# A change to a kernel

A Trainium2 kernel in Tile for eight cores. Each change is traced through the code before it is run; then its result is given, and at the end why.

## The inputs

From the reference program:

~~~python
kernel_name = 'mk_seq_preln_d1_jaxref_r8_8ba3ef'
~~~

The reference program's inputs, by name, type and shape, before any split over the cores:

~~~text
L0_attn_x: bfloat16 [4, 1024, 128]
L0_attn_Wq: bfloat16 [128, 128]
L0_attn_bq: bfloat16 [128]
L0_attn_Wk: bfloat16 [128, 128]
L0_attn_bk: bfloat16 [128]
L0_attn_Wv: bfloat16 [128, 128]
L0_attn_bv: bfloat16 [128]
L0_attn_Wo: bfloat16 [128, 128]
L0_attn_bo: bfloat16 [128]
L0_ffn_Wg: bfloat16 [128, 8]
L0_ffn_Ws1: bfloat16 [128, 256]
L0_ffn_Ws3: bfloat16 [128, 256]
L0_ffn_Ws2: bfloat16 [256, 128]
L0_ffn_We1: bfloat16 [8, 128, 256]
L0_ffn_We3: bfloat16 [8, 128, 256]
L0_ffn_We2: bfloat16 [8, 256, 128]
~~~

## The kernel

This version passes the check below.

~~~python
from contextlib import ExitStack
import ml_dtypes
import numpy as np
from concourse import bass, mybir
BF = mybir.dt.bfloat16
FH = mybir.dt.float16
F32 = mybir.dt.float32
ACT = mybir.ActivationFunctionType
ALU = mybir.AluOpType
ENG = mybir.EngineType
EPS = 1e-5
H, NS = 16, 4
MASKED = -60000.0
SCALE = 1.0 / float(np.sqrt(8.0))
def input_shard_spec():
    return {"L0_attn_x": (("core_a", "core_b"), None, None)}
def kernel(tc, ins, outs):
    nc = tc.nc
    out = outs[0]
    x = ins["L0_attn_x"]
    par = nc.gpsimd.partition_id() & 1
    par_pe = {}
    k = np.arange(128)[:, None]
    i = np.arange(64)[None, :]
    masks = np.stack([np.where(k <= 2 * i + p, 0.0, MASKED) for p in range(2)], 0).astype(np.float16)
    mask_d = nc.inline_tensor(masks, name="causal_masks")
    hm = np.zeros((128, H, 128), np.float16)
    for h in range(H):
        hm[8 * h : 8 * h + 8, h, :] = 1.0
    hm_d = nc.inline_tensor(hm, name="head_masks")
    eyes = np.stack([np.eye(128, dtype=ml_dtypes.bfloat16).view(np.float16), np.eye(128, dtype=np.float16)], 1)
    id_d = nc.inline_tensor(eyes, name="idents_bf_fh")
    sel = np.zeros((8, 8, 128), np.float16)
    for e in range(8):
        sel[e, e, :] = 1.0
    sel_d = nc.inline_tensor(sel, name="expert_sel")
    with ExitStack() as st:
        cp = st.enter_context(tc.sbuf_pool(name="const", bufs=1))
        wk = st.enter_context(tc.sbuf_pool(name="work", bufs=2))
        pp = st.enter_context(tc.sbuf_pool(name="probs", bufs=8))
        sm = st.enter_context(tc.sbuf_pool(name="small", bufs=4))
        ff = st.enter_context(tc.sbuf_pool(name="ffn", bufs=4))
        psS = st.enter_context(tc.psum_pool(name="psS", bufs=2))
        psA = st.enter_context(tc.psum_pool(name="psA", bufs=1))
        fb = st.enter_context(tc.sbuf_pool(name="ffnb", bufs=18))
        tl = st.enter_context(tc.sbuf_pool(name="tail", bufs=10))
        psH = st.enter_context(tc.psum_pool(name="psH", bufs=2))
        x_sb = cp.tile([128, 8, 128], BF, name="x_sb")
        xv = x[0].rearrange("(s p) d -> p s d", p=128)
        idents = cp.tile([128, 2, 128], FH, name="idents")
        ident, idh = idents[:, 0, :].bitcast(BF), idents[:, 1, :]
        wraw = cp.tile([128, 4, 128], BF, name="wraw")
        bqk = cp.tile([128, 2], BF, name="bqk")
        hmask = cp.tile([128, H, 128], FH, name="hmask")
        bvo = cp.tile([128, 2, 128], BF, name="bvo")
        cmask = cp.tile([128, 64], FH, name="cmask")
        xq = cp.tile([128, NS, 128], BF, name="xq")
        wg = cp.tile([128, 8], BF, name="wg")
        esel = cp.tile([8, 8, 128], FH, name="esel")
        w1 = cp.tile([128, 9, 256], BF, name="w1")
        w3 = cp.tile([128, 9, 256], BF, name="w3")
        w2 = cp.tile([128, 9, 2, 128], BF, name="w2")
        def attn_in(nm):
            return ins["L0_attn_" + nm]
        def ffn_in(nm):
            return ins["L0_ffn_" + nm]
        nc.sync.dma_start(out=x_sb[:, 0:2, :], in_=xv[:, 0:2, :])
        nc.scalar.dma_start(out=idents[:], in_=id_d[:, :, :])
        nc.sync.dma_start(out=wraw[:, 0, :], in_=attn_in("Wq")[:, :])
        nc.scalar.dma_start(out=wraw[:, 1, :], in_=attn_in("Wk")[:, :])
        nc.sync.dma_start(out=hmask[:, 0:8, :], in_=hm_d[:, 0:8, :])
        nc.sync.dma_start(out=bqk[:, 0:1], in_=attn_in("bq")[:, None])
        nc.sync.dma_start(out=bqk[:, 1:2], in_=attn_in("bk")[:, None])
        nc.gpsimd.dma_start(out=cmask[:], in_=mask_d[bass.ds(par, 1), :, :].rearrange("o k i -> (o k) i"))
        nc.sync.dma_start(out=x_sb[:, 2:4, :], in_=xv[:, 2:4, :])
        nc.sync.dma_start(out=wraw[:, 2, :], in_=attn_in("Wv")[:, :])
        nc.sync.dma_start(out=bvo[:, 0, :], in_=attn_in("bv")[None, :].to_broadcast([128, 128]))
        nc.sync.dma_start(out=hmask[:, 8:16, :], in_=hm_d[:, 8:16, :])
        nc.sync.dma_start(out=x_sb[:, 4:8, :], in_=xv[:, 4:8, :])
        nc.sync.dma_start(out=wraw[:, 3, :], in_=attn_in("Wo")[:, :])
        nc.sync.dma_start(out=bvo[:, 1, :], in_=attn_in("bo")[None, :].to_broadcast([128, 128]))
        nc.gpsimd.dma_start(
            out=xq[:], in_=x[0].rearrange("(j p t) d -> p j t d", p=128, t=2)[:, :, bass.ds(par, 1), :].rearrange("p j t d -> p j (t d)")
        )
        nc.sync.dma_start(out=wg[:], in_=ffn_in("Wg")[:, :])
        nc.sync.dma_start(out=esel[:], in_=sel_d[:, :, :])
        nc.sync.dma_start(out=w1[:, 8, :], in_=ffn_in("Ws1")[:, :])
        nc.sync.dma_start(out=w3[:, 8, :], in_=ffn_in("Ws3")[:, :])
        nc.sync.dma_start(out=w2[:, 8], in_=ffn_in("Ws2").rearrange("(c f) d -> f c d", f=128))
        nc.sync.dma_start(out=w1[:, 0:8, :], in_=ffn_in("We1").rearrange("e d f -> d e f"))
        nc.sync.dma_start(out=w3[:, 0:8, :], in_=ffn_in("We3").rearrange("e d f -> d e f"))
        for c in range(2):
            nc.sync.dma_start(out=w2[:, 0:8, c, :], in_=ffn_in("We2").rearrange("e (c f) d -> c f e d", f=128)[c])
        nhalf = cp.tile([128, 8], F32, name="nhalf")
        vaug = cp.tile([128, 8, H, 9], BF, name="vaug")
        bqkf = cp.tile([128, 2], F32, name="bqkf")
        idf = cp.tile([128, 128], F32, name="idf")
        wT = cp.tile([128, 3, 128], BF, name="wT")
        woT = cp.tile([128, 128], F32, name="woT")
        epst = cp.tile([128, 1], F32, name="epst")
        xn = cp.tile([128, 8, 128], FH, name="xn")
        xT = cp.tile([128, 8, 128], FH, name="xT")
        kT = cp.tile([128, 8, 128], FH, name="kT")
        qm = [cp.tile([128, H, 128], FH, name=f"qm{j}") for j in range(NS)]
        mv = cp.tile([128, 8, 2], F32, name="mv")
        rstd = cp.tile([128, 8], F32, name="rstd")
        xb = cp.tile([128, NS, 128], F32, name="xb")
        osb = [cp.tile([128, 128], BF, name=f"osb{j}") for j in range(NS)]
        every = [cp.tile([128, 8, 128], BF, name=f"every{j}") for j in range(NS)]
        xTq = xT[:].rearrange("p s t -> p (s t)").rearrange("p (j i t) -> p j i t", j=NS, t=2)
        sched = tc.manual_schedule(engines={ENG.PE, ENG.Activation, ENG.DVE, ENG.Pool})
        st.enter_context(sched)
        qs = {}
        def bn(src, mvt):
            stt = sm.tile([128, 6], F32, name="bnst")
            nc.vector.bn_stats(stt[:], src)
            nc.vector.bn_aggr(mvt, stt[:])
        def p_stats(j):
            stt = sm.tile([128, 2, 6], F32, name="bnst2")
            for n in range(2):
                nc.vector.bn_stats(stt[:, n, :], x_sb[:, 2 * j + n, :])
            for n in range(2):
                nc.vector.bn_aggr(mv[:, 2 * j + n, :], stt[:, n, :])
        def p_rstd_pool(j):
            sl = slice(2 * j, 2 * j + 2)
            ve = sm.tile([128, 2], F32, name="ve")
            nc.vector.tensor_scalar_add(ve[:], mv[:, sl, 1], EPS)
            nc.gpsimd.tensor_tensor(rstd[:, sl], ve[:], nhalf[:, 0:2], ALU.pow)
        def p_xn(j, eng):
            for s in (2 * j, 2 * j + 1):
                eng.tensor_scalar(xn[:, s, :], x_sb[:, s, :], mv[:, s, 0:1], rstd[:, s : s + 1], ALU.subtract, ALU.mult)
        def p_xT_mm(j):
            pt = psH.tile([128, 2, 128], FH, tag="hg", name="pt")
            for s in (2 * j, 2 * j + 1):
                nc.tensor.transpose(pt[:, s - 2 * j, :], xn[:, s, :], idh)
            return pt
        def p_xT_cp(j, pt):
            nc.vector.tensor_copy(xT[:, 2 * j : 2 * j + 2, :], pt[:])
        def p_qk_mm(j):
            pk = psH.tile([128, 512], F32, tag="hg", name="pk")
            nc.tensor.matmul(pk[:, 0:128], wT[:, 0, :], xTq[:, j, :, bass.ds(par_pe[0], 1)], start=True, stop=True)
            nc.tensor.matmul(pk[:, 256:512], wT[:, 1, :], xT[:, 2 * j : 2 * j + 2, :], start=True, stop=True)
            return pk
        def p_qk_cp(j, pk):
            q = wk.tile([128, 128], FH, name="q")
            qs[j] = q
            nc.vector.tensor_scalar_add(q[:], pk[:, 0:128], bqkf[:, 0:1])
            kp = pk[:, 256:512].rearrange("p (s t) -> p s t", s=2)
            kt = kT[:, 2 * j : 2 * j + 2, :]
            if j == 0:
                nc.scalar.activation(kt, kp, ACT.Identity, bias=bqkf[:, 1:2])
            else:
                nc.vector.tensor_scalar_add(kt, kp, bqkf[:, 1:2])
        def p_qm(j, eng, h0, n):
            eng.tensor_tensor(qm[j][:, h0 : h0 + n, :], qs[j][:].unsqueeze(1).to_broadcast([128, n, 128]), hmask[:, h0 : h0 + n, :], ALU.mult)
        def p_v_mm(j):
            pv_ = psH.tile([128, 2, 128], F32, tag="hg", name="pvp")
            for s in (2 * j, 2 * j + 1):
                nc.tensor.matmul(pv_[:, s - 2 * j, :], xT[:, s, :], wT[:, 2, :], start=True, stop=True)
            return pv_
        def p_v_cp(j, pv_):
            for s in (2 * j, 2 * j + 1):
                nc.vector.tensor_tensor(
                    vaug[:, s, :, 0:8],
                    pv_[:, s - 2 * j, :].rearrange("p (h d) -> p h d", h=H),
                    bvo[:, 0, :].rearrange("p (h d) -> p h d", h=H),
                    ALU.add,
                )
        def p_wT_mm(n):
            pw = psH.tile([128, 128], BF, tag="hg", name="pw")
            nc.tensor.transpose(pw[:], wraw[:, n, :], ident)
            return pw
        def p_wT_cp(n, pw):
            nc.vector.tensor_copy(woT[:] if n == 3 else wT[:, n, :], pw[:])
        units = []
        for j in range(NS):
            order = [2 * j, 2 * j + 1] + list(range(2 * j))
            for kb in order:
                if kb == 2 * j + 1:
                    units.append((j, kb, list(range(16)), 64))
                else:
                    units.append((j, kb, list(range(8)), 0))
                    units.append((j, kb, list(range(8, 16)), 0))
        n_u = len(units)
        s_tiles, p_tiles, pv_t = {}, {}, {}
        last_of = {j: max(u for u in range(n_u) if units[u][0] == j) for j in range(NS)}
        pv_left = {j: sum(len(un[2]) for un in units if un[0] == j) for j in range(NS)}
        pv_first = {j: True for j in range(NS)}
        def e_qk(u):
            j, kb, heads, c0 = units[u]
            n = len(heads)
            s = psS.tile([128, 1024], F32, tag="S", name="S")
            s_tiles[u] = s
            for g in range(2):
                hs = heads[g * n // 2 : (g + 1) * n // 2]
                m = kb >= 2 * j
                nc.tensor.matmul(
                    s[:, 512 * g : 512 * (g + 1)], kT[:, kb, :], qm[j][:, hs[0] : hs[-1] + 1, c0:128], start=True, stop=not m
                )
                if m:
                    sv = s[:, 512 * g : 512 * (g + 1)].rearrange("p (h q) -> p h q", h=n // 2)[:, :, 0:64]
                    nc.tensor.matmul(sv, idh, cmask[:].unsqueeze(1).to_broadcast([128, n // 2, 64]), start=False, stop=True)
        def e_exp(u):
            j, kb, heads, c0 = units[u]
            n, w = len(heads), 128 - c0
            p = pp.tile([128, n, w], BF, tag="P", name="P")
            p_tiles[u] = p
            nc.scalar.activation(p[:], s_tiles.pop(u)[:].rearrange("p (h q) -> p h q", h=n), ACT.Exp, scale=SCALE)
        def e_pv(u):
            j, kb, heads, c0 = units[u]
            if j not in pv_t:
                pv_t[j] = psA.tile([128, H, 9], F32, tag="pv", name="pv")
            p = p_tiles.pop(u)
            for a, h in enumerate(heads):
                pv_left[j] -= 1
                nc.tensor.matmul(
                    pv_t[j][c0:128, h, :], p[:, a, :], vaug[:, kb, h, :], start=pv_first[j], stop=pv_left[j] == 0, skip_group_check=True
                )
                pv_first[j] = False
        x1s, x2Ts, ys = {}, {}, {}
        def misc(shape, dt, name):
            return psA.tile(shape, dt, tag="misc", name=name)
        attn = {}
        def normalise(j):
            pv = pv_t[j]
            rl = sm.tile([128, H], F32, name="rl")
            a = wk.tile([128, H, 8], F32, name="a")
            attn[j] = a
            return [
                lambda: nc.vector.reciprocal(rl[:], pv[:, :, 8]),
                lambda: nc.vector.tensor_tensor(a[:], pv[:, :, 0:8], rl[:].unsqueeze(2).to_broadcast([128, H, 8]), ALU.mult),
            ]
        def g_post(j):
            a = attn[j]
            yield []
            pt = misc([128, 128], F32, "pat")
            nc.tensor.transpose(pt[:], a[:].rearrange("p h d -> p (h d)"), idf[:])
            yield None
            aT = wk.tile([128, 128], F32, name="aT")
            yield [lambda: nc.vector.tensor_copy(aT[:], pt[:])]
            po = misc([128, 128], F32, "po")
            nc.tensor.matmul(po[:], aT[:], woT[:], start=True, stop=True)
            yield None
            x1 = wk.tile([128, 128], F32, name="x1")
            x1s[j] = x1
            mv2 = sm.tile([128, 2], F32, name="mv2")
            stt = sm.tile([128, 6], F32, name="bnst")
            ve = sm.tile([128, 1], F32, name="ve2")
            yield [
                lambda: nc.vector.tensor_tensor(x1[:], po[:], xb[:, j, :], ALU.add),
                lambda: nc.vector.bn_stats(stt[:], x1[:]),
                lambda: nc.vector.bn_aggr(mv2[:], stt[:]),
                lambda: nc.vector.tensor_scalar_add(ve[:], mv2[:, 1:2], EPS),
            ]
            r2 = sm.tile([128, 1], F32, name="r2")
            nc.gpsimd.tensor_tensor(r2[:], ve[:], nhalf[:, 0:1], ALU.pow)
            yield None
            xn2 = wk.tile([128, 128], FH, name="xn2")
            yield [lambda: nc.vector.tensor_scalar(xn2[:], x1[:], mv2[:, 0:1], r2[:], ALU.subtract, ALU.mult)]
            pt2 = misc([128, 128], FH, "pt2")
            nc.tensor.transpose(pt2[:], xn2[:], idh)
            yield None
            x2T = wk.tile([128, 9, 128], FH, name="x2T")
            x2Ts[j] = x2T
            yield [lambda: nc.vector.tensor_copy(x2T[:, 8, :], pt2[:])]
            pg = misc([128, 8], F32, "pg")
            pgs[j] = pg
            nc.tensor.matmul(pg[:], x2T[:, 8, :], wg[:], start=True, stop=True)
            yield None
        pgs, ths = {}, {}
        def e_gate(j):
            ths[j] = sm.tile([128, 8], F32, name="th")
            nc.scalar.activation(ths[j][:], pgs.pop(j)[:], ACT.Tanh, scale=0.5)
        def topk(th):
            g = sm.tile([128, 8], F32, name="g")
            m8 = sm.tile([128, 8], F32, name="m8")
            den = sm.tile([128, 1], F32, name="den")
            rest = sm.tile([128, 8], F32, name="rest")
            rden = sm.tile([128, 1], F32, name="rden")
            seln = sm.tile([128, 8], F32, name="seln")
            wgt = sm.tile([128, 8], FH, name="wgt")
            return wgt, [
                lambda: nc.vector.tensor_scalar(g[:], th[:], 0.5, 0.5, ALU.mult, ALU.add),
                lambda: nc.vector.max(m8[:], g[:]),
                lambda: nc.vector.memset(m8[:, 2:8], -1.0),
                lambda: nc.vector.tensor_tensor(den[:], m8[:, 0:1], m8[:, 1:2], ALU.add),
                lambda: nc.vector.match_replace(rest[:], m8[:], g[:], 0.0),
                lambda: nc.vector.reciprocal(rden[:], den[:]),
                lambda: nc.vector.tensor_tensor(seln[:], g[:], rest[:], ALU.subtract),
                lambda: nc.vector.tensor_scalar(wgt[:], seln[:], rden[:], None, ALU.mult),
            ]
        def g_route(j):
            wgt, ops = topk(ths[j])
            yield ops
            pwt = misc([8, 128], FH, "pwt")
            nc.tensor.transpose(pwt[:], wgt[:], idh)
            yield None
            wgT = sm.tile([8, 128], FH, name="wgT")
            yield [lambda: nc.vector.tensor_copy(wgT[:], pwt[:])]
            x2T = x2Ts[j]
            for c in range(2):
                pb = misc([128, 4, 128], F32, "pb")
                for e in range(4):
                    nc.tensor.matmul(pb[:, e, :], esel[:, 4 * c + e, :], wgT[:], start=True, stop=True)
                yield None
                yield [
                    lambda pb=pb, c=c: nc.vector.tensor_tensor(
                        x2T[:, 4 * c : 4 * c + 4, :], pb[:], x2T[:, 8, :].unsqueeze(1).to_broadcast([128, 4, 128]), ALU.mult
                    )
                ]
                todo.extend((j, e) for e in range(4 * c, 4 * c + 4))
            yield None
        def run(gen):
            for r in gen:
                for op in r or ():
                    op()
        def mm_h(o, j, e):
            for f in range(2):
                nc.tensor.matmul(o[:, f, :], w1[:, e, 128 * f : 128 * f + 128], x2Ts[j][:, 8, :], start=True, stop=True)
        def mm_g(o, j, e):
            for f in range(2):
                nc.tensor.matmul(o[:, f, :], w3[:, e, 128 * f : 128 * f + 128], x2Ts[j][:, e, :], start=True, stop=True)
        def mm_y(j, b, e, first, last):
            for f in range(2):
                nc.tensor.matmul(ys[j][:], b[:, f, :], w2[:, e, f, :], start=first and f == 0, stop=last and f == 1)
        ORDER = (8, 0, 1, 2, 3, 4, 5, 6, 7)
        prods = {}
        y_done = []
        def f_mm(j, e):
            hg = psH.tile([128, 2, 2, 128], F32, tag="hg", name="hg")
            mm_h(hg[:, 0], j, e)
            mm_g(hg[:, 1], j, e)
            return hg
        def f_tanh(hg):
            t = ff.tile([128, 2, 128], BF, name="t")
            nc.scalar.activation(t[:], hg[:, 0], ACT.Tanh, scale=0.5)
            return t
        def f_prod(j, e, hg, t):
            a = ff.tile([128, 2, 128], BF, name="fa")
            b = fb.tile([128, 2, 128], BF, name="fb")
            prods[j, e] = b[:]
            return [
                lambda: nc.vector.scalar_tensor_tensor(a[:], t[:], 1.0, hg[:, 0], ALU.add, ALU.mult),
                lambda: nc.vector.tensor_tensor(b[:], a[:], hg[:, 1], ALU.mult),
            ]
        def y_part(last):
            return (8, 0, 1, 2, 3) if last == 3 else (4, 5, 6, 7)
        def y_begin(j, last):
            ys[j] = misc([128, 128], F32, "y")
            es = y_part(last)
            for e in es:
                mm_y(j, prods[j, e], e, e == es[0], e == es[-1])
        def y_end(j, last):
            nxt = osb[j] if last == 7 else wk.tile([128, 128], F32, name="x1y")
            nc.vector.scalar_tensor_tensor(nxt[:], ys[j][:], 1.0 / 6.0, x1s[j][:], ALU.mult, ALU.add)
            x1s[j] = nxt
            y_done.append((j, last))
        def e_out(j, k):
            nc.vector.scalar_tensor_tensor(osb[j][:], ys[j][:], k, x1s[j][:], ALU.mult, ALU.add)
        def wide_h(s, j, es):
            for n, e in enumerate(es):
                mm_h(s[:, n], j, e)
        def wide_g(s, j, es):
            for n, e in enumerate(es):
                mm_g(s[:, n], j, e)
        def wide_silu(h, es):
            a = tl.tile([128, len(es), 2, 128], BF, tag="tsilu", name="tsilu")
            nc.scalar.activation(a[:], h[:, 0 : len(es)], ACT.Silu)
            return a
        def wide_prod(a, g, j, es, k):
            b = tl.tile([128, len(es), 2, 128], BF, tag="tprod", name="tprod")
            nc.vector.scalar_tensor_tensor(b[:], a[:], k, g[:, 0 : len(es)], ALU.mult, ALU.mult)
            for n, e in enumerate(es):
                prods[j, e] = b[:, n]
        def wide_tile():
            s = psS.tile([128, 2, 2, 2, 128], F32, tag="S", name="S")
            return s[:, 0], s[:, 1]
        def tail(j, jp, left):
            jobs = [left[n : n + 2] for n in range(0, len(left), 2)]
            for op in normalise(j):
                op()
            post = g_post(j)
            def stage():
                for op in next(post):
                    op()
                next(post)
            def job(es):
                h, g = wide_tile()
                wide_h(h, jp, es)
                wide_g(g, jp, es)
                return es, g, wide_silu(h, es)
            def job_end(es, g, a):
                wide_prod(a, g, jp, es, 2.0)
            stage()
            live = [job(es) for es in jobs[:2]]
            stage()
            stage()
            for jb in live:
                job_end(*jb)
            live = [job(es) for es in jobs[2:4]]
            stage()
            for jb in live[:1]:
                job_end(*jb)
            stage()
            for jb in live[1:]:
                job_end(*jb)
            assert len(jobs) <= 4 and left[-1] == 7
            rest = [e for e in ORDER if e in (4, 5, 6, 7) or (jp, 3) not in y_done]
            e_gate(j)
            hg = psH.tile([128, 2, 1, 2, 128], F32, tag="hg", name="hg8")
            mm_h(hg[:, 0, 0], j, 8)
            mm_g(hg[:, 1, 0], j, 8)
            pairs = [[0, 1], [2, 3], [4, 5], [6, 7]]
            silu = [None] * 4
            h_t, g_t = [None] * 4, [None] * 4
            a8 = wide_silu(hg[:, 0], [8])
            for n in range(2):
                h_t[n], g_t[n] = wide_tile()
                wide_h(h_t[n], j, pairs[n])
                silu[n] = wide_silu(h_t[n], pairs[n])
            route = g_route(j)
            for op in next(route):
                op()
            next(route)
            ys[jp] = psA.tile([128, 128], F32, tag="pv", name="y_prev")
            for e in rest:
                mm_y(jp, prods[jp, e], e, e == rest[0], e == 7)
            wide_prod(a8, hg[:, 1], j, [8], 1.0)
            run(route)
            e_out(jp, 1.0 / 6.0)
            send(jp)
            h_t[2] = psA.tile([128, 2, 2, 128], F32, tag="pv", name="h45")[:]
            wide_h(h_t[2], j, pairs[2])
            silu[2] = wide_silu(h_t[2], pairs[2])
            ys[j] = misc([128, 128], F32, "y")
            mm_y(j, prods[j, 8], 8, True, False)
            for n in range(4):
                if n == 2:
                    g_t[2] = psH.tile([128, 2, 2, 128], F32, tag="hg", name="g45")[:]
                wide_g(g_t[n], j, pairs[n])
                wide_prod(silu[n], g_t[n], j, pairs[n], 1.0)
                if n == 0:
                    h_t[3], g_t[3] = wide_tile()
                    wide_h(h_t[3], j, pairs[3])
                    silu[3] = wide_silu(h_t[3], pairs[3])
                if n > 0:
                    for e in pairs[n - 1]:
                        mm_y(j, prods[j, e], e, False, False)
            for e in pairs[3]:
                mm_y(j, prods[j, e], e, False, e == 7)
            e_out(j, 1.0 / 3.0)
        ov = out.rearrange("b (j p t) d -> j p b t d", j=NS, t=2)
        def send(j):
            inc = cc.remote_dma_broadcast_einops(every[j][:], osb[j][:], remote_sem=cc.sems[j], repeat="R p f -> S p R f")
            cc.wait_inc(cc.sems[j], inc, acquire=[every[j][:]])
            nc.sync.dma_start(out=ov[j], in_=every[j][:].rearrange("p (b t) d -> p b t d", t=2))
        cc = st.enter_context(tc.collective(replica_groups=[list(range(8))], shared_outs=[e[:] for e in every], sems=NS))
        warm = cp.tile([128, 512], FH, name="warm")
        nc.vector.memset(warm[:], 0.0)
        nc.vector.memset(epst[:], EPS)
        nc.gpsimd.memset(nhalf[:], -0.5)
        nc.gpsimd.memset(vaug[:, :, :, 8:9], 1.0)
        nc.gpsimd.tensor_copy(idf[:], ident)
        wps = psA.tile([128, 512], F32, tag="misc", name="wps")
        def warm_up(n, w=512):
            for _ in range(n):
                nc.tensor.matmul(wps[:, 0:w], warm[:, 0:128], warm[:, 0:w], start=True, stop=True)
        warm_up(4)
        par_pe[0] = nc.tensor.partition_id() & 1
        warm_up(1)
        p_stats(0)
        sd = sm.tile([128, 2], F32, name="sd")
        nc.scalar.activation(sd[:], mv[:, 0:2, 1], ACT.Sqrt, bias=epst[:])
        nc.vector.reciprocal(rstd[:, 0:2], sd[:])
        pw = psH.tile([128, 2, 128], BF, tag="hg", name="pwqk")
        for n in range(2):
            nc.tensor.transpose(pw[:, n, :], wraw[:, n, :], ident)
            warm_up(3, 128)
        nc.scalar.copy(wT[:, 0:2, :], pw[:])
        nc.scalar.preload_act_table(ACT.Exp)
        p_xn(0, nc.vector)
        pt = p_xT_mm(0)
        warm_up(4, 128)
        p_xT_cp(0, pt)
        p_stats(1)
        p_rstd_pool(1)
        nc.vector.tensor_copy(bqkf[:], bqk[:])
        pk = p_qk_mm(0)
        warm_up(4)
        p_qk_cp(0, pk)
        p_qm(0, nc.vector, 0, 4)
        p_qm(0, nc.vector, 4, 4)
        e_qk(0)
        p_qm(0, nc.vector, 8, 8)
        p_xn(1, nc.vector)
        e_qk(1)
        pw = p_wT_mm(2)
        pt = p_xT_mm(1)
        p_wT_cp(2, pw)
        p_xT_cp(1, pt)
        pk = p_qk_mm(1)
        pvp = p_v_mm(0)
        p_qk_cp(1, pk)
        p_qm(1, nc.vector, 0, 4)
        p_qm(1, nc.vector, 4, 4)
        p_v_cp(0, pvp)
        def g_prologue():
            p_stats(2)
            p_rstd_pool(2)
            yield [lambda: p_qm(1, nc.vector, 8, 8)]
            pw = p_wT_mm(3)
            yield None
            yield [lambda: p_wT_cp(3, pw), lambda: p_xn(2, nc.vector)]
            pvp = p_v_mm(1)
            nc.gpsimd.tensor_tensor(xb[:], xq[:], bvo[:, 1, :].unsqueeze(1).to_broadcast([128, NS, 128]), ALU.add)
            yield None
            yield [lambda: p_v_cp(1, pvp)]
            pt = p_xT_mm(2)
            yield None
            yield [lambda: p_xT_cp(2, pt), lambda: p_stats(3), lambda: p_rstd_pool(3)]
            pk = p_qk_mm(2)
            yield None
            yield [lambda: p_qk_cp(2, pk)]
            p_qm(2, nc.gpsimd, 0, 4)
            pvp = p_v_mm(2)
            yield None
            p_qm(2, nc.gpsimd, 4, 4)
            yield [lambda: p_v_cp(2, pvp), lambda: p_xn(3, nc.vector)]
            pt = p_xT_mm(3)
            yield None
            p_qm(2, nc.gpsimd, 8, 4)
            yield [lambda: p_xT_cp(3, pt)]
            pk = p_qk_mm(3)
            yield None
            p_qm(2, nc.gpsimd, 12, 4)
            yield [lambda: p_qk_cp(3, pk)]
            pvp = p_v_mm(3)
            yield None
            yield [lambda: p_v_cp(3, pvp)]
            for g in range(0, H, 4):
                p_qm(3, nc.gpsimd, g, 4)
                yield None
                yield []
            yield None
        todo = []
        def g_slot_post(j):
            yield from g_post(j)
            todo.append((j, 8))
            yield from g_route(j)
        def resume(queue):
            while queue:
                r = next(queue[0], "end")
                if r != "end":
                    return r
                queue.pop(0)
            return None
        def weave(streams):
            streams = [list(x) for x in streams if x]
            while streams:
                for x in streams:
                    x.pop(0)()
                streams = [x for x in streams if x]
        pros, posts = [g_prologue()], []
        pend_pv, flight, cooked, y_jobs, y_live, phase = [], [], [], [], None, "dve"
        for u in range(n_u):
            e_exp(u)
            ready = cooked
            cooked = [(j, e, hg, f_tanh(hg)) for j, e, hg in flight]
            for j in list(pgs):
                e_gate(j)
            if 2 <= u + 1 < n_u:
                e_qk(u + 1)
            fresh = any(w >= 0 and units[w][0] != units[u][0] for w in (u - 1, u - 2))
            pend_pv.append((u + (2 if fresh or u < 8 else 1), u))
            streams = []
            for dl, v in sorted(pend_pv):
                if dl <= u:
                    e_pv(v)
                    pend_pv.remove((dl, v))
                    if pv_left[units[v][0]] == 0 and units[v][0] < NS - 1:
                        streams.append(normalise(units[v][0]))
                        posts.append(g_slot_post(units[v][0]))
            if y_live:
                streams.append([lambda: y_end(*y_live)])
            if phase == "dve" and posts:
                streams.append(resume(posts))
                phase = "pe" if posts else "dve"
            done = []
            for j, e, hg, t in ready:
                streams.append(f_prod(j, e, hg, t))
                if e in (3, 7):
                    done.append((j, e))
            streams.append(resume(pros))
            weave(streams)
            if y_live and y_live[1] == 7:
                send(y_live[0])
            y_live = None
            if y_jobs:
                y_live = y_jobs.pop(0)
                y_begin(*y_live)
            elif phase == "pe":
                resume(posts)
                phase = "dve"
            resume(pros)
            y_jobs.extend(done)
            flight = []
            if todo and u < n_u - 2:
                j, e = todo.pop(0)
                flight.append((j, e, f_mm(j, e)))
        nc.scalar.preload_act_table_set("silu_and_others")
        for dl, v in sorted(pend_pv):
            e_pv(v)
        assert not flight
        for j, e, hg, t in cooked:
            for op in f_prod(j, e, hg, t):
                op()
        if y_live:
            y_end(*y_live)
        assert not posts and all(j == NS - 2 for j, e in todo), (len(posts), y_jobs, todo)
        tail(NS - 1, NS - 2, [e for j, e in todo])
        send(NS - 1)
~~~

## The check

Each version is built for the chip and then run in the instruction-level simulator with its race detector on. The run must end, and the outputs must be finite and agree with the reference within bounds. A version can fail by a data race, a semaphore race, a deadlock, NaN or inf, wrong values, a read of memory that it has not written, or a refusal by the build. The simulator fills memory that was never written with NaN and refuses most reads of bytes that still belong to an earlier tile. Tile gives a tile its slot at its first write; tiles of one tag take their slots in the order in which the code first writes them, while other ready work may be reordered; a deadlock over slots is found when the kernel is built.

## Change 1, to the kernel above

~~~diff
--- before.py
+++ after.py
@@ -147,7 +147,7 @@
             nc.vector.tensor_scalar_add(q[:], pk[:, 0:128], bqkf[:, 0:1])
             kp = pk[:, 256:512].rearrange("p (s t) -> p s t", s=2)
             kt = kT[:, 2 * j : 2 * j + 2, :]
-            if j == 0:
+            if j < 2:
                 nc.scalar.activation(kt, kp, ACT.Identity, bias=bqkf[:, 1:2])
             else:
                 nc.vector.tensor_scalar_add(kt, kp, bqkf[:, 1:2])
@@ -232,12 +232,12 @@
             ]
         def g_post(j):
             a = attn[j]
-            yield []
-            pt = misc([128, 128], F32, "pat")
-            nc.tensor.transpose(pt[:], a[:].rearrange("p h d -> p (h d)"), idf[:])
-            yield None
             aT = wk.tile([128, 128], F32, name="aT")
-            yield [lambda: nc.vector.tensor_copy(aT[:], pt[:])]
+            pt = []
+            def tr_a():
+                pt.append(misc([128, 128], F32, "pat"))
+                nc.tensor.transpose(pt[0][:], a[:].rearrange("p h d -> p (h d)"), idf[:])
+            yield [tr_a, lambda: nc.vector.tensor_copy(aT[:], pt[0][:])]
             po = misc([128, 128], F32, "po")
             nc.tensor.matmul(po[:], aT[:], woT[:], start=True, stop=True)
             yield None
@@ -256,13 +256,17 @@
             nc.gpsimd.tensor_tensor(r2[:], ve[:], nhalf[:, 0:1], ALU.pow)
             yield None
             xn2 = wk.tile([128, 128], FH, name="xn2")
-            yield [lambda: nc.vector.tensor_scalar(xn2[:], x1[:], mv2[:, 0:1], r2[:], ALU.subtract, ALU.mult)]
-            pt2 = misc([128, 128], FH, "pt2")
-            nc.tensor.transpose(pt2[:], xn2[:], idh)
-            yield None
             x2T = wk.tile([128, 9, 128], FH, name="x2T")
             x2Ts[j] = x2T
-            yield [lambda: nc.vector.tensor_copy(x2T[:, 8, :], pt2[:])]
+            pt2 = []
+            def tr_x():
+                pt2.append(misc([128, 128], FH, "pt2"))
+                nc.tensor.transpose(pt2[0][:], xn2[:], idh)
+            yield [
+                lambda: nc.vector.tensor_scalar(xn2[:], x1[:], mv2[:, 0:1], r2[:], ALU.subtract, ALU.mult),
+                tr_x,
+                lambda: nc.vector.tensor_copy(x2T[:, 8, :], pt2[0][:]),
+            ]
             pg = misc([128, 8], F32, "pg")
             pgs[j] = pg
             nc.tensor.matmul(pg[:], x2T[:, 8, :], wg[:], start=True, stop=True)
@@ -271,14 +275,14 @@
         def e_gate(j):
             ths[j] = sm.tile([128, 8], F32, name="th")
             nc.scalar.activation(ths[j][:], pgs.pop(j)[:], ACT.Tanh, scale=0.5)
-        def topk(th):
+        def topk(th, dt):
             g = sm.tile([128, 8], F32, name="g")
             m8 = sm.tile([128, 8], F32, name="m8")
             den = sm.tile([128, 1], F32, name="den")
             rest = sm.tile([128, 8], F32, name="rest")
             rden = sm.tile([128, 1], F32, name="rden")
             seln = sm.tile([128, 8], F32, name="seln")
-            wgt = sm.tile([128, 8], FH, name="wgt")
+            wgt = sm.tile([128, 8], dt, name="wgt")
             return wgt, [
                 lambda: nc.vector.tensor_scalar(g[:], th[:], 0.5, 0.5, ALU.mult, ALU.add),
                 lambda: nc.vector.max(m8[:], g[:]),
@@ -290,8 +294,10 @@
                 lambda: nc.vector.tensor_scalar(wgt[:], seln[:], rden[:], None, ALU.mult),
             ]
         def g_route(j):
-            wgt, ops = topk(ths[j])
-            yield ops
+            wgt, ops = topk(ths[j], FH)
+            yield ops[:4]
+            yield None
+            yield ops[4:]
             pwt = misc([8, 128], FH, "pwt")
             nc.tensor.transpose(pwt[:], wgt[:], idh)
             yield None
@@ -377,6 +383,8 @@
             return s[:, 0], s[:, 1]
         def tail(j, jp, left):
             jobs = [left[n : n + 2] for n in range(0, len(left), 2)]
+            assert len(jobs) <= 4 and left[-1] == 7
+            live, rest = [], [e for e in ORDER if e in (4, 5, 6, 7) or (jp, 3) not in y_done]
             for op in normalise(j):
                 op()
             post = g_post(j)
@@ -384,71 +392,97 @@
                 for op in next(post):
                     op()
                 next(post)
-            def job(es):
-                h, g = wide_tile()
-                wide_h(h, jp, es)
-                wide_g(g, jp, es)
-                return es, g, wide_silu(h, es)
-            def job_end(es, g, a):
-                wide_prod(a, g, jp, es, 2.0)
+            def job():
+                if jobs:
+                    es = jobs.pop(0)
+                    h, g = wide_tile()
+                    wide_h(h, jp, es)
+                    wide_g(g, jp, es)
+                    live.append((es, g, wide_silu(h, es)))
+            def job_end():
+                if live:
+                    es, g, a = live.pop(0)
+                    wide_prod(a, g, jp, es, 2.0)
             stage()
-            live = [job(es) for es in jobs[:2]]
+            job()
+            job()
             stage()
+            job_end()
+            job()
             stage()
-            for jb in live:
-                job_end(*jb)
-            live = [job(es) for es in jobs[2:4]]
-            stage()
-            for jb in live[:1]:
-                job_end(*jb)
-            stage()
-            for jb in live[1:]:
-                job_end(*jb)
-            assert len(jobs) <= 4 and left[-1] == 7
-            rest = [e for e in ORDER if e in (4, 5, 6, 7) or (jp, 3) not in y_done]
+            job_end()
             e_gate(j)
-            hg = psH.tile([128, 2, 1, 2, 128], F32, tag="hg", name="hg8")
-            mm_h(hg[:, 0, 0], j, 8)
-            mm_g(hg[:, 1, 0], j, 8)
-            pairs = [[0, 1], [2, 3], [4, 5], [6, 7]]
-            silu = [None] * 4
-            h_t, g_t = [None] * 4, [None] * 4
-            a8 = wide_silu(hg[:, 0], [8])
-            for n in range(2):
-                h_t[n], g_t[n] = wide_tile()
-                wide_h(h_t[n], j, pairs[n])
-                silu[n] = wide_silu(h_t[n], pairs[n])
-            route = g_route(j)
-            for op in next(route):
+            h_t, g_t, silu = {}, {}, {}
+            def e_h(es, h, g):
+                h_t[es], g_t[es] = h, g
+                wide_h(h, j, es)
+                silu[es] = wide_silu(h, es)
+            def e_g(es):
+                for n, e in enumerate(es):
+                    for f in range(2):
+                        nc.tensor.matmul(
+                            g_t[es][:, n, f, :], w3[:, e, 128 * f : 128 * f + 128], x2Ts[j][:, 8, :], start=True, stop=True
+                        )
+            P = ((0, 1), (2, 3), (4, 5), (6, 7))
+            e_h(P[0], *wide_tile())
+            e_g(P[0])
+            job_end()
+            job()
+            wgt, ops = topk(ths[j], F32)
+            for op in ops:
                 op()
-            next(route)
-            ys[jp] = psA.tile([128, 128], F32, tag="pv", name="y_prev")
+            if jobs or len(live):
+                job_end()
+            e_h(P[1], *wide_tile())
+            e_g(P[1])
+            e_h(P[2], *[psH.tile([128, 2, 2, 128], F32, tag="hg", name="hg45")[:] for _ in range(2)])
+            e_g(P[2])
+            ys[jp] = misc([128, 128], F32, "y_prev")
             for e in rest:
                 mm_y(jp, prods[jp, e], e, e == rest[0], e == 7)
-            wide_prod(a8, hg[:, 1], j, [8], 1.0)
-            run(route)
+            wide_prod(silu[P[0]], g_t[P[0]], j, P[0], 1.0)
+            Y, scaled = {}, {}
+            def e_Y(es, tag):
+                Y[es] = psA.tile([128, 2, 128], F32, tag=tag, name="Y")
+                for n, e in enumerate(es):
+                    for f in range(2):
+                        nc.tensor.matmul(Y[es][:, n, :], prods[j, e][:, f, :], w2[:, e, f, :], start=f == 0, stop=f == 1)
+            def e_scale(es):
+                for n, e in enumerate(es):
+                    scaled[e] = wk.tile([128, 128], FH, name=f"scaled{e}")
+                    nc.scalar.activation(scaled[e][:], Y[es][:, n, :], ACT.Identity, scale=wgt[:, e : e + 1])
+            e_h(P[3], *wide_tile())
+            e_g(P[3])
+            e_Y(P[0], "pv")
             e_out(jp, 1.0 / 6.0)
             send(jp)
-            h_t[2] = psA.tile([128, 2, 2, 128], F32, tag="pv", name="h45")[:]
-            wide_h(h_t[2], j, pairs[2])
-            silu[2] = wide_silu(h_t[2], pairs[2])
-            ys[j] = misc([128, 128], F32, "y")
-            mm_y(j, prods[j, 8], 8, True, False)
-            for n in range(4):
-                if n == 2:
-                    g_t[2] = psH.tile([128, 2, 2, 128], F32, tag="hg", name="g45")[:]
-                wide_g(g_t[n], j, pairs[n])
-                wide_prod(silu[n], g_t[n], j, pairs[n], 1.0)
-                if n == 0:
-                    h_t[3], g_t[3] = wide_tile()
-                    wide_h(h_t[3], j, pairs[3])
-                    silu[3] = wide_silu(h_t[3], pairs[3])
-                if n > 0:
-                    for e in pairs[n - 1]:
-                        mm_y(j, prods[j, e], e, False, False)
-            for e in pairs[3]:
-                mm_y(j, prods[j, e], e, False, e == 7)
-            e_out(j, 1.0 / 3.0)
+            wide_prod(silu[P[1]], g_t[P[1]], j, P[1], 1.0)
+            e_scale(P[0])
+            y3 = psS.tile([128, 2, 2, 2, 128], F32, tag="S", name="y3")
+            ys[j] = y3[:, 0, 0, 0, :]
+            def e_acc(es):
+                for e in es:
+                    nc.tensor.matmul(ys[j][:], idh, scaled[e][:], start=e == 0, stop=False)
+            e_Y(P[1], "misc")
+            wide_prod(silu[P[2]], g_t[P[2]], j, P[2], 1.0)
+            hg8 = psH.tile([128, 2, 1, 2, 128], F32, tag="hg", name="hg8")
+            e_h((8,), hg8[:, 0], hg8[:, 1])
+            e_g((8,))
+            e_acc(P[0])
+            e_scale(P[1])
+            wide_prod(silu[P[3]], g_t[P[3]], j, P[3], 1.0)
+            e_Y(P[2], "pv")
+            e_acc(P[1])
+            e_scale(P[2])
+            wide_prod(silu[(8,)], g_t[(8,)], j, (8,), 1.0)
+            e_Y(P[3], "misc")
+            e_acc(P[2])
+            e_scale(P[3])
+            for f in range(2):
+                nc.tensor.matmul(ys[j][:], prods[j, 8][:, f, :], w2[:, 8, f, :], start=False, stop=False)
+            for e in P[3]:
+                nc.tensor.matmul(ys[j][:], idh, scaled[e][:], start=False, stop=e == 7)
+            nc.vector.scalar_tensor_tensor(osb[j][:], ys[j][:], 1.0 / 3.0, x1s[j][:], ALU.mult, ALU.add)
         ov = out.rearrange("b (j p t) d -> j p b t d", j=NS, t=2)
         def send(j):
             inc = cc.remote_dma_broadcast_einops(every[j][:], osb[j][:], remote_sem=cc.sems[j], repeat="R p f -> S p R f")
@@ -491,53 +525,62 @@
         p_qm(0, nc.vector, 0, 4)
         p_qm(0, nc.vector, 4, 4)
         e_qk(0)
+        p_xn(1, nc.vector)
+        pt = p_xT_mm(1)
         p_qm(0, nc.vector, 8, 8)
-        p_xn(1, nc.vector)
         e_qk(1)
-        pw = p_wT_mm(2)
-        pt = p_xT_mm(1)
-        p_wT_cp(2, pw)
         p_xT_cp(1, pt)
         pk = p_qk_mm(1)
-        pvp = p_v_mm(0)
+        e_exp(0)
+        e_exp(1)
         p_qk_cp(1, pk)
+        e_qk(2)
+        pw = p_wT_mm(2)
         p_qm(1, nc.vector, 0, 4)
         p_qm(1, nc.vector, 4, 4)
-        p_v_cp(0, pvp)
+        p_wT_cp(2, pw)
         def g_prologue():
-            p_stats(2)
-            p_rstd_pool(2)
-            yield [lambda: p_qm(1, nc.vector, 8, 8)]
+            yield [lambda: p_stats(2), lambda: p_rstd_pool(2)]
+            pvp0 = p_v_mm(0)
+            yield None
+            yield [lambda: p_v_cp(0, pvp0), lambda: p_qm(1, nc.vector, 8, 8)]
             pw = p_wT_mm(3)
             yield None
-            yield [lambda: p_wT_cp(3, pw), lambda: p_xn(2, nc.vector)]
-            pvp = p_v_mm(1)
             nc.gpsimd.tensor_tensor(xb[:], xq[:], bvo[:, 1, :].unsqueeze(1).to_broadcast([128, NS, 128]), ALU.add)
-            yield None
-            yield [lambda: p_v_cp(1, pvp)]
-            pt = p_xT_mm(2)
-            yield None
-            yield [lambda: p_xT_cp(2, pt), lambda: p_stats(3), lambda: p_rstd_pool(3)]
-            pk = p_qk_mm(2)
-            yield None
-            yield [lambda: p_qk_cp(2, pk)]
+            yield [lambda: p_xn(2, nc.vector), lambda: p_wT_cp(3, pw)]
+            pvp1 = p_v_mm(1)
+            pt2 = p_xT_mm(2)
+            yield None
+            yield [lambda: p_xT_cp(2, pt2), lambda: p_v_cp(1, pvp1)]
+            pk2 = p_qk_mm(2)
+            yield None
+            yield [lambda: p_qk_cp(2, pk2), lambda: p_stats(3), lambda: p_rstd_pool(3)]
+            pvp2 = p_v_mm(2)
+            yield None
             p_qm(2, nc.gpsimd, 0, 4)
-            pvp = p_v_mm(2)
+            yield [lambda: p_v_cp(2, pvp2)]
             yield None
             p_qm(2, nc.gpsimd, 4, 4)
-            yield [lambda: p_v_cp(2, pvp), lambda: p_xn(3, nc.vector)]
-            pt = p_xT_mm(3)
+            yield [lambda: p_xn(3, nc.vector)]
             yield None
             p_qm(2, nc.gpsimd, 8, 4)
-            yield [lambda: p_xT_cp(3, pt)]
-            pk = p_qk_mm(3)
+            yield []
+            pt3 = p_xT_mm(3)
             yield None
             p_qm(2, nc.gpsimd, 12, 4)
-            yield [lambda: p_qk_cp(3, pk)]
-            pvp = p_v_mm(3)
-            yield None
-            yield [lambda: p_v_cp(3, pvp)]
-            for g in range(0, H, 4):
+            yield [lambda: p_xT_cp(3, pt3)]
+            yield None
+            yield []
+            pk3 = p_qk_mm(3)
+            yield None
+            yield [lambda: p_qk_cp(3, pk3)]
+            yield None
+            p_qm(3, nc.gpsimd, 0, 4)
+            yield []
+            pvp3 = p_v_mm(3)
+            yield None
+            yield [lambda: p_v_cp(3, pvp3)]
+            for g in range(4, H, 4):
                 p_qm(3, nc.gpsimd, g, 4)
                 yield None
                 yield []
@@ -561,31 +604,34 @@
                     x.pop(0)()
                 streams = [x for x in streams if x]
         pros, posts = [g_prologue()], []
-        pend_pv, flight, cooked, y_jobs, y_live, phase = [], [], [], [], None, "dve"
+        pend_pv, flight, cooked, y_jobs, y_live, phase, fin = [], [], [], [], None, "dve", []
         for u in range(n_u):
-            e_exp(u)
+            if u > 1:
+                e_exp(u)
             ready = cooked
             cooked = [(j, e, hg, f_tanh(hg)) for j, e, hg in flight]
             for j in list(pgs):
                 e_gate(j)
-            if 2 <= u + 1 < n_u:
+            if 3 <= u + 1 < n_u:
                 e_qk(u + 1)
             fresh = any(w >= 0 and units[w][0] != units[u][0] for w in (u - 1, u - 2))
-            pend_pv.append((u + (2 if fresh or u < 8 else 1), u))
-            streams = []
+            pend_pv.append((u + (3 if fresh else 2 if u < 8 else 1), u))
+            streams = [normalise(j) for j in fin]
+            posts.extend(g_slot_post(j) for j in fin)
+            fin = []
             for dl, v in sorted(pend_pv):
                 if dl <= u:
                     e_pv(v)
                     pend_pv.remove((dl, v))
                     if pv_left[units[v][0]] == 0 and units[v][0] < NS - 1:
-                        streams.append(normalise(units[v][0]))
-                        posts.append(g_slot_post(units[v][0]))
+                        fin.append(units[v][0])
             if y_live:
                 streams.append([lambda: y_end(*y_live)])
             if phase == "dve" and posts:
                 streams.append(resume(posts))
                 phase = "pe" if posts else "dve"
             done = []
+            streams = [[f for x in streams if x for f in x]]
             for j, e, hg, t in ready:
                 streams.append(f_prod(j, e, hg, t))
                 if e in (3, 7):
~~~

### Trace

1. The diff, in order.
- `p_qk_cp`: the K copy of j=1 moves from DVE to ACT (`kT[:, 2:4]`, tag hg).
- `g_post`: both transposes become list entries (tag misc), leaving 3 list/None pairs instead of 5.
- `topk`/`g_route`: `wgt` takes a dtype, and the eight ops split 4+4.
- `tail`: rewritten. Gates are applied after W2 as `scaled{e}` (wk, FP16). It uses S, hg, pv and misc, and sums into `y3`.
- Prologue: `e_exp(0)`, `e_exp(1)` and `e_qk(2)` are hoisted, `p_v_mm(0)` moves into `g_prologue`, and that generator is regrouped.
- Main loop: fresh PV delay becomes 3, `normalise` is deferred through `fin`, and the early streams are flattened.

2. PSUM space. psS takes 2 x 4 KiB (4 banks), psA takes pv and misc (2), and psH takes 2. All 8 banks are used. `Y` is 1 KiB, `hg45` 2 KiB and `hg8` 2 KiB, so each fits one bank. `y3` has the old S shape. The `scaled{e}` tags add 8 x 2 x 256 B = 4 KiB of SBUF. The constants come to about 66 KiB and the rings about 60 KiB, far under 208 KiB.

3. Prologue. Can `p_xn(1)` read an unwritten rstd? `p_rstd_pool(1)` is written earlier. The hg order is pwqk, pt0, pk0, pt1, pk1, pw2, and each tile's reader is traced before the second tile after it is written. `e_qk(2)` needs a third S tile; `e_exp(0)` and `e_exp(1)` stand before it. Unit 2 is (0, kb 1, c0=64): `kT[:,1]` comes from `p_qk_cp(0)`, and all of qm[0] is written by then. ACT runs exp0, exp1, kT(1), and none of these needs a later PE instruction.

4. First trips. u=0: stats(2), then `p_v_mm(0)`, whose wT[:,2] was copied by `p_wT_cp(2)`. u=1: `p_v_cp(0)`, qm(1) heads 8-15. u=2: `e_exp(2)`, `e_qk(3)` (kT[:,2], qm[1] heads 0-7 ready), `e_pv(0)` with deadline 2. Its `vaug[:,0]` was written at u=1. `e_qk(4)` at u=3 finds heads 8-15.

5. Later prologue. v_cp1 is at u=3, qk_cp2 at 4, v_cp2 at 5, qk_cp3 at 10 and v_cp3 at 12. qm(2) ends at u=8, before `e_qk(10)` at u=9; qm(3) ends at 14, before `e_qk(21)` at 20. At u=2 both `pvp1` and `pt2` are taken, filling hg, after `p_wT_cp(3)`; both are read at u=3 before `pk2`.

6. PV order. There are 3+7+11+15=36 units, starting at 0, 3, 10 and 21. Deadlines for j=1 are u3:6, u4:7, u5:7. For j=2 they are u10:13, u11:14, u12:13, so the order is 10, 12, 11. Is a column group written wrongly? Unit 10 head 0 has start=True over partitions 0:128, clearing the bank's bits. Unit 12 writes heads 8-15 on 64:128: clear bits, so it overwrites. Unit 11 then overwrites quadrants 0-1 and adds in quadrants 2-3. The Trainium skill puts the bits per quadrant and column, and 64 is a quadrant edge, so the sums are right. j=3 (21, 23, 22) is alike.

7. pv slot. Does deferring `normalise` let the next pv tile be written before its reader? Units of j=0 end at u=4, normalise is at 5, and the next PV is at 6. j=1 ends at 10, normalise 11, next 13. j=2 ends at 21, normalise 22, next 24. Each reader is traced first.

8. Flattening. The order inside is normalise, `y_end`, post list. `tr_a` allocates misc after any `y_end` read. `attn[j]` is set when `normalise(j)` is called, before `resume(posts)`. `pg` is read by `e_gate` at the next u. `y_begin` replaces the "pe" resume, so a y tile and a post tile never overlap in trace order. `y_end(*y_live)` runs before `y_live = None`.

9. Loop run by hand. Post 0 starts at u=5, (0,8) flies at 8, and (0,0)-(0,7) at 11-18. Post 1 starts at 13, (1,8) flies at 19, and 0-7 at 20-27; y slots steal u=17 and 21. Post 2 starts at 23, steals are at 26 and 30, and its last None is at 32; `posts` empties at 33. (2,8) flies at 28, and (2,0), (2,1), (2,2) at 31, 32, 33. `left` = [3,4,5,6,7]: 3 jobs, last 7. All asserts hold, and (2,2) gets its product at u=35.

10. Tail generator. Three `stage()` calls match three list/None pairs; the last writes `pg`, then `e_gate(3)`. `job_end` has enough calls for 3 jobs. `rest` is all nine experts, each with a product.

11. Tail slots. S: job1, job2, job3 (after end 1), P0 (after end 2), P1 (after end 3), P3 (after prod P0), y3 (after prod P1). hg: h45, g45, then hg8 once silu(P2) frees h45. pv: pv3, Y(P0), then Y(P2) after `e_scale(P0)`. misc: pg, y_prev, Y(P1) after `e_out(jp)`, Y(P3) after `e_scale(P1)`. Each releaser is traced before its waiter. In `hg8`, `e_g((8,))` waits for silu8 by bank; silu8 sits behind scale(P0), which needs the earlier Y(P0) and the earlier `wgt`. There is no cycle.

12. Tail values. Y has tokens on partitions, so `scale=wgt[:, e:e+1]` is the token's gate and F32 is a legal pointer scalar. The product is linear in g, so scaling after W2 is the same sum. `ys[j]` starts only at e==0, expert 8 uses start=False, and stop is at 7. A second `start` inside Y follows a finished group. Factors: jp uses 2.0 with 1/6, j uses 1.0 with 1/3. FP16 rounding of each scaled term is small.

13. Rings. x2T and x1 for j=3 take the slots of j=1, last used by u=27. tprod sees 3+5=8 of 10. The P ring holds about 4 of 8.

14. Weighing: no step found a fault. The riskiest access is unit 11's matmul over half-set bits in the pv bank, closed by `start=pv_first[j]` on unit 10 and c0=64. Next is the tail slot chain, closed by step 11. The version is expected to pass.

Verdict before the run: it passes the check (chance of passing: 84 in 100).

### Result

The version passed the check.

## Why change 1 passed

A near version read memory that it had not written, or went out of bounds:

~~~text
concourse.bass_interp.WorkerFailure: Worker process crashed during simulation: 1 (exit code 1), 2 (exit code 1), 3 (exit code 1), 4 (exit code 1), 5 (exit code 1), 6 (exit code 1), 7 (exit code 1), 8 (exit code 1)
Worker 1 raised RuntimeError: Attempt to read data for sbuf tensor vaug_165 (id: 20) accessed memory that's partially uninitialized
(The other workers' errors are in this exception's `raised`, and on stderr.)
~~~

From that version to this one:

~~~diff
--- before.py
+++ after.py
@@ -544,9 +544,9 @@
             pvp0 = p_v_mm(0)
             yield None
-            yield [lambda: p_qm(1, nc.vector, 8, 8), lambda: p_xn(2, nc.vector)]
+            yield [lambda: p_v_cp(0, pvp0), lambda: p_qm(1, nc.vector, 8, 8)]
             pw = p_wT_mm(3)
             yield None
             nc.gpsimd.tensor_tensor(xb[:], xq[:], bvo[:, 1, :].unsqueeze(1).to_broadcast([128, NS, 128]), ALU.add)
-            yield [lambda: p_v_cp(0, pvp0), lambda: p_wT_cp(3, pw)]
+            yield [lambda: p_xn(2, nc.vector), lambda: p_wT_cp(3, pw)]
             pvp1 = p_v_mm(1)
             pt2 = p_xT_mm(2)
~~~

The most fragile place is the V projection, which this change moves out of the straight-line prologue into `g_prologue`. The rule, from the check and the message, is that `vaug` must be written before it is read, and the code's own order sets this.

`pend_pv` gives unit 0 the deadline 2, so `e_pv(0)` is issued at u=2, before that trip's `weave(streams)`. It reads `vaug[:, 0, h, :]`. At u=0 the generator yields the `p_stats(2)` list and then runs `p_v_mm(0)`. At u=1 the line `yield [lambda: p_v_cp(0, pvp0), lambda: p_qm(1, nc.vector, 8, 8)]` fills blocks 0 and 1, one trip early.

In the near version `p_v_cp(0, pvp0)` stood one list later, beside `p_wT_cp(3, pw)`. It therefore ran in the u=2 weave, after `e_pv(0)` had been issued. Only column 8 had been set, by the Pool `memset` of 1.0, which fits "vaug_165 ... partially uninitialized". The message does not name the reader, but only `e_pv` reads `vaug`, and `e_pv(0)` is the only call of it issued before that copy. In this version `p_xn(2, nc.vector)` takes the later list, and its first reader `p_xT_mm(2)` still follows it.

The tail also holds. Each PSUM slot's last reader is issued before the tile that takes the slot, and gating after W2 is linear.

On a chip. No chip run of this version is shown, and a pass in the simulator leaves that open.

The trace in hindsight. The forecast was right. Step 4 decided it: `e_pv(0)` has deadline 2 and "Its `vaug[:,0]` was written at u=1", which is exactly the margin the near version lost. Step 14 ranked other places as riskiest, the half-set bits and then the tail slots. Recounted and confirmed: 36 units, deadlines 13, 14, 13 for units 10 to 12, steals at 17, 21, 26 and 30, three tail jobs, and 8 of 10 `tprod` slots.

One figure is loose. Step 2's "constants come to about 66 KiB" sums to about 63 KiB, which changes nothing. Its "rings about 60 KiB" holds only without the `scaled{e}` tags; with them the rings come to about 65 KiB, still far under the limit.

The result settles the doubt about the out-of-order PV sums for the simulator only, and the doubt about the tail's slot chain already at the build, where a deadlock over slots is found.

To carry over. When a producer moves into a generator resumed once or twice per trip, number its trip and compare it with the first consumer's deadline, counting a consumer issued before the weave as earlier than that trip's list.
